# A change to a kernel

A Trainium2 kernel in raw Bass. Each change is traced through the code before it is run; then its result is given, and at the end why.

## The inputs

The reference program's inputs, by name, type and shape:

~~~text
x: float32 [8, 128, 256]
ctx_2048: float32 [8, 128, 256]
g_xattn: float32 [2]
g_ffn: float32 [2]
L0_xattn_ssm_kernel: float32 [16, 256]
L0_xattn_D: float32 [16]
L0_ffn_base_W: float32 [256, 256]
L0_ffn_router_W: float32 [32, 256]
L0_ffn_A: float32 [64, 256]
L0_ffn_B: float32 [256, 64]
L0_ffn_biases: float32 [64]
L1_xattn_wq: float32 [256, 256]
L1_xattn_bq: float32 [256]
L1_xattn_wkv: float32 [512, 256]
L1_xattn_bkv: float32 [512]
L1_xattn_wp: float32 [256, 256]
L1_xattn_bp: float32 [256]
L1_ffn_gate: float32 [8, 256]
L1_ffn_expert_bias: float32 [8]
L1_ffn_w1: float32 [8, 128, 256]
L1_ffn_w2: float32 [8, 256, 128]
L1_ffn_w3: float32 [8, 128, 256]
L1_ffn_shared_w1: float32 [128, 256]
L1_ffn_shared_w2: float32 [256, 128]
L1_ffn_shared_w3: float32 [128, 256]
~~~

## The kernel

This version passes the check below. Parts that the changes do not touch are left out, as marked.

~~~python
from contextlib import ExitStack
import concourse.bass as bass
from concourse import mybir
F32 = mybir.dt.float32
BF16 = mybir.dt.bfloat16
ALU = mybir.AluOpType
ACT = mybir.ActivationFunctionType
AX = mybir.AxisListType
P = 128
VW = 32
NB = 8
DM = 256
NH0, HD0 = 16, 8
NL = DM // P
NH1, HD1 = 16, 16
NR, RP, TOPK = 64, 2, 8
NE, HID = 8, 128
GT = 4
NG = NB // GT
# ... lines 20 to 24 left out
GONE = -3.0e38
FULL = 3.0e38
NS = 14
D_AT, BIAS_AT = 0, NH0
# ... lines 29 to 32 left out
ROWS = G_AT + 4
class Steps:
    def __init__(self, eng, sem):
        self.eng, self.sem, self.n = eng, sem, 0
    def mark(self, ins):
        ins.then_inc(self.sem, 1)
        self.n += 1
    def wait(self):
        self.eng.wait_ge(self.sem, self.n)
def build(nc, x, ctxr, kpad, consts, rows, cols, wff, bt, wkv, wqp, gate, w1, w3, w2, sw1, sw3, sw2, out):
    with ExitStack() as ctx:
        def sb(name, shape, dt=F32):
            return ctx.enter_context(nc.sbuf_tensor(name, shape, dt))
        def sem(name):
            return ctx.enter_context(nc.semaphore(name))
        PS = ctx.enter_context(nc.psum_tensor("PS", [P, 8, 512], F32))
        X = sb("X", [P, NB, DM])
        CT = sb("CT", [P, NL, NB, P])
# ... lines 51 to 54 left out
        CON = sb("CON", [P, 2 * P + 8])
        ROW = sb("ROW", [P, ROWS])
# ... lines 57 to 59 left out
        WKV = sb("WKV", [P, NL, 2 * DM])
        WQP = sb("WQP", [P, 4, DM])
        IDB = sb("IDB", [P, P], BF16)
        TG = sb("TG", [P, 4])
        MV = sb("MV", [P, NB, 2])
        ST6 = sb("ST6", [P, NB, 6])
# ... lines 66 to 71 left out
        SWPB = sb("SWPB", [P, DM])
        BPG = sb("BPG", [P, DM])
        ONES = sb("ONES", [P, P])
        SM = sb("SM", [P, 512])
        I = CON[:, 0:P]
# ... lines 77 to 92 left out
        FE = t(2 * 32).rearrange("p (a n) -> p a n", a=2)
        FE1 = t(2 * 32).rearrange("p (a n) -> p a n", a=2)
        FS = t(2 * 32).rearrange("p (a n) -> p a n", a=2)
        FL = t(2 * NR).rearrange("p (a n) -> p a n", a=2)
        FR = t(2 * NR).rearrange("p (a n) -> p a n", a=2)
        FSP = t(2 * NR).rearrange("p (a n) -> p a n", a=2)
        FM8 = t(2 * 8).rearrange("p (a n) -> p a n", a=2)
        FSUM = t(2)
        FRS = t(2)
        FMG = t(2 * NR).rearrange("p (a n) -> p a n", a=2)
# ... lines 103 to 106 left out
        W1 = t(NL * NE * HID, BF16).rearrange("p (k e n) -> p k e n", k=NL, e=NE)
        W3 = t(NL * NE * HID, BF16).rearrange("p (k e n) -> p k e n", k=NL, e=NE)
        W2 = t(NE * DM, BF16).rearrange("p (e n) -> p e n", e=NE)
        SW1 = t(NL * HID).rearrange("p (k n) -> p k n", k=NL)
        SW3 = t(NL * HID).rearrange("p (k n) -> p k n", k=NL)
        SW2 = t(DM)
        GW = t(NL * NE).rearrange("p (k n) -> p k n", k=NL)
        HST = t(512)
        XPB = t(NB * DM).rearrange("p (b d) -> p b d", b=NB)
        t = carve(R2)
        WQI = t(4 * DM, BF16).rearrange("p (w k n) -> p w k n", w=2, k=NL)
# ... lines 118 to 130 left out
        AQ = t(2 * DM, BF16).rearrange("p (a d) -> p a d", a=2)
        AQT = t(2 * DM, BF16).rearrange("p (a k n) -> p a k n", a=2, k=NL)
        AQH = t(2 * DM).rearrange("p (a c n) -> p a c n", a=2, c=2)
# ... lines 134 to 142 left out
        XBT = t(2 * NL * 512, BF16).rearrange("p (a k n) -> p a k n", a=2, k=NL)
        Q0 = t(2 * DM).rearrange("p (a d) -> p a d", a=2)
        Y = t(2 * DM).rearrange("p (a d) -> p a d", a=2)
# ... lines 146 to 149 left out
        MZT = t2(NG * NL * 512).rearrange("p (g k n) -> p g k n", g=NG, k=NL)
        HS = t(2 * 512).rearrange("p (a n) -> p a n", a=2)
        HT = t(2 * 512, BF16).rearrange("p (a n) -> p a n", a=2)
        AM, AS, AR = SM[:, 0:8], SM[:, 8:16], SM[:, 16:24]
# ... lines 154 to 178 left out
        wev = sem("wev")
        swp = sem("swp")
        ktr, kev = sem("ktr"), sem("kev")
        vtr, vev = sem("vtr"), sem("vev")
        isum = sem("isum")
        x1 = sem("x1")
        f_ln, f_rs, f_z = sem("f_ln"), sem("f_rs"), sem("f_z")
        f_tr, f_zt, f_mm = sem("f_tr"), sem("f_zt"), sem("f_mm")
        f_ex, f_rt, f_mt, f_me, f_lo, x2 = (sem("f_ex"), sem("f_rt"), sem("f_mt"), sem("f_me"), sem("f_lo"),
                                            sem("x2"))
        ones_s = sem("ones_s")
        v_ones = sem("v_ones")
        xpb = sem("xpb")
        a_ln, a_rs, a_z, a_zq = sem("a_ln"), sem("a_rs"), sem("a_z"), sem("a_zq")
        a_tr, a_zt, a_mm, a_q0, a_qt, a_q = (sem("a_tr"), sem("a_zt"), sem("a_mm"), sem("a_q0"), sem("a_qt"),
                                             sem("a_q"))
        a_s, a_mx, a_sub, a_et, a_ex, a_pv = (sem("a_s"), sem("a_mx"), sem("a_sub"), sem("a_et"), sem("a_ex"),
                                              sem("a_pv"))
        o_pe, o_nt = sem("o_pe"), sem("o_nt")
        o_n, o_q, o_tr, o_ev, o_mm, o_y, x3 = (sem("o_n"), sem("o_q"), sem("o_tr"), sem("o_ev"), sem("o_mm"),
                                               sem("o_y"), sem("x3"))
        m_ln, m_rs, m_z, m_tr, m_zt, m_gl, m_ge, m_gt = (sem("m_ln"), sem("m_rs"), sem("m_z"), sem("m_tr"),
                                                         sem("m_zt"), sem("m_gl"), sem("m_ge"), sem("m_gt"))
        e_xb, e_tr, e_td, e_h, e_si, e_ht, e_acc = (sem("e_xb"), sem("e_tr"), sem("e_td"), sem("e_h"),
# ... lines 203 to 208 stand in the diff
        MGT = 2 * GT + 4
        block = ctx.enter_context(nc.Block())
        def pool_has(h):
            return h % 2 == 1 and h < 13
        def dve_sums(n):
            return n % 4 == 3
        def products(eng, a, h):
            k = CT[:, a, :, HD0 * h:HD0 * h + HD0]
# ... lines 217 to 224 stand in the diff
            for n in range(len(TC) - 1):
                lo, hi = TC[n], TC[n + 1]
                src = bass.AP(kpad.tensor, lo * 384, [[1, P], [384, hi - lo], [1, 2 * P]])
                sp.dma_start(T[:, lo:hi, :], src).then_inc(L["k%d" % n], 16)
            sp.dma_start(WKV[:, :, :], wkv).then_inc(L["wkv"], 16)
# ... lines 230 to 232 left out
            for name, dst, src in (("gate", GW, gate), ("sw1", SW1, sw1), ("sw3", SW3, sw3)):
                sp.dma_start(dst, src).then_inc(L[name], 16)
            sp.dma_start(SW2, sw2).then_inc(L["sw2"], 16)
            for b in range(NB):
                sp.wait_ge(x4, b + 1)
                sp.dma_start(out[b], X[:, b, :]).then_inc(stored, 16)
            sp.wait_ge(stored, 16 * NB)
        @block.gpsimd
        def _(pool):
            nc.gpsimd.memset(ONES[:, :], 1.0).then_inc(ones_s, 1)
# ... lines 243 to 245 left out
            def sums(n):
# ... lines 247 to 253 left out
                nc.gpsimd.tensor_tensor(SUM[:, n % 2, :, n // 2, :], A2[:, m % 2, :, 0, :], A2[:, m % 2, :, 1, :],
                                        ALU.add).then_inc(sum_p, 1)
# ... lines 256 to 265 left out
            for name, dst, src in (("w1", W1, w1), ("w3", W3, w3), ("w2", W2, w2)):
                pool.dma_start(dst, src).then_inc(L[name], 16)
            pool.wait_ge(prep, PREP)
            def block_keys(b):
                if b == 0:
# ... lines 271 to 279 stand in the diff
            def bias_rows(b):
                pool.wait_ge(x2, b + 1)
                nc.gpsimd.tensor_tensor(XPB[:, b, :], X[:, b, :], BPG[:, :], ALU.add).then_inc(xpb, 1)
            def finish(b):
                pool.wait_ge(o_y, b + 1)
                nc.gpsimd.tensor_tensor(Y[:, b % 2, :], Y[:, b % 2, :], SWPB[:, :], ALU.mult).then_inc(o_sc, 1)
                pool.wait_ge(o_sc, b + 1)
                nc.gpsimd.tensor_tensor(X[:, b, :], Y[:, b % 2, :], XPB[:, b, :], ALU.add).then_inc(x3, 1)
            def expert_rows(u):
                g, e = divmod(u, NE)
                pool.wait_ge(m_gt, MGT * (g + 1))
                if u >= 2:
                    pool.wait_ge(e_tr, u - 1)
                for j in range(GT):
                    b = GT * g + j
# ... lines 295 to 312 stand in the diff
        def _(act):
            act.dma_start(X[:, :, :], x).then_inc(L["x"], 16)
            act.dma_start(CON[:, :], consts).then_inc(L["con"], 16)
            act.dma_start(ROW[:, :], rows.to_broadcast([P, ROWS])).then_inc(L["row"], 16)
# ... lines 317 to 319 left out
            nc.scalar.activation(TG[:, :], ROW[:, G_AT:G_AT + 4], ACT.Tanh).then_inc(gates, 1)
            nc.scalar.preload_act_table_set("natural_log_exp_and_others")
            act.wait_ge(ones_s, 2)
            def rstd(sem_in, count, lo, hi, done, base):
# ... lines 324 to 327 left out
                nc.scalar.activation(RS[:, lo:hi], LNV[:, lo:hi], ACT.Exp, scale=-0.5).then_inc(done, 1)
# ... lines 329 to 339 left out
            def keys_out(u):
                g, c = divmod(u, 2)
                act.wait_ge(ktr, u + 1)
                nc.scalar.activation(KT[:, c, GT * g:GT * g + GT, :],
                                     PS[:, 4, :].rearrange("p (b m) -> p b m", b=GT),
                                     ACT.Identity, bias=COL[:, 2 + c:3 + c]).then_inc(kev, 1)
# ... lines 346 to 352 left out
            def f_exp(b):
                act.wait_ge(f_mm, b + 1)
                nc.scalar.activation(FE[:, b % 2, :], PS[:, 6 + b % 2, 0:32], ACT.Exp, scale=-1.0
                                     ).then_inc(f_ex, 1)
            def f_mev(b):
                act.wait_ge(f_mt, b + 1)
                nc.scalar.activation(FMT[0:NR, b % 2, :], PS[0:NR, 2 + b % 2, 0:P], ACT.Copy, scale=LORA
                                     ).then_inc(f_me, 1)
            def a_rstd(b):
                rstd(a_ln, 2 * (b + 1), b, b + 1, a_rs, 2 * b)
            def a_zq_(b):
                act.wait_ge(a_z, 5 * (b + 1))
                nc.scalar.activation(AQ[:, b % 2, :], AT_[:, b % 2, :], ACT.Copy, bias=-ROUND).then_inc(a_zq, 1)
# ... lines 366 to 380 stand in the diff
                nc.scalar.activation(ET[:, b % 2, 4 * k:4 * k + 4, :],
                                     PS[:, 4 + k % 2, :].rearrange("p (h n) -> p h n", h=4), ACT.Exp
                                     ).then_inc(a_ex, 1)
# ... lines 384 to 386 left out
            def o_q_(b):
                act.wait_ge(o_n, 6 * (b + 1))
                nc.scalar.activation(OQ[:, b % 2, :], OT_[:, b % 2, :], ACT.Copy, bias=-ROUND).then_inc(o_q, 1)
            def o_y_(b):
                act.wait_ge(o_mm, b + 1)
                if b >= 2:
                    act.wait_ge(x3, b - 1)
                nc.scalar.activation(Y[:, b % 2, :], PS[:, 6, P:P + DM], ACT.Copy, scale=OS[:, b:b + 1]
                                     ).then_inc(o_y, 1)
# ... lines 396 to 400 left out
            def m_rstd(b):
                rstd(m_ln, 2 * (b + 1), b, b + 1, m_rs, 2 * b)
            def m_zt_(b):
                act.wait_ge(m_tr, b + 1)
                nc.scalar.copy(MZT[:, b // GT, :, P * (b % GT):P * (b % GT) + P],
                               PS[:, 6, 0:DM].rearrange("p (k n) -> p k n", k=NL)).then_inc(m_zt, 1)
            def m_ge_(g):
                act.wait_ge(m_gl, g + 1)
                if g >= 1:
# ... lines 410 to 439 stand in the diff
                if s >= 1:
                    a_exp(s - 1, 0)
                if s >= 5:
                    m_rstd(s - 5)
# ... lines 444 to 462 left out
                if s + 3 < NB:
                    a_zq_(s + 3)
                if s >= 5:
                    m_zt_(s - 5)
            m_ge_(0)
            for b in range(NB - 2, NB):
                m_rstd(b - 2)
                o_q_(b)
# ... lines 471 to 488 stand in the diff
            st = Steps(dve, ln0)
            st_z = Steps(dve, z0)
            def toeplitz(h):
                if h in TC:
                    dve.wait_ge(L["k%d" % TC.index(h)], 16)
                V_.scalar_tensor_tensor(T[:, h, 0:P], J, ROW[:, D_AT + h:D_AT + h + 1], T[:, h, 0:P],
                                        ALU.mult, ALU.add).then_inc(toep, 1)
# ... lines 496 to 575 left out
            def values_out(b):
                if b == 0:
                    dve.wait_ge(v_ones, 2)
                dve.wait_ge(vtr, b + 1)
                V_.tensor_tensor(V[:, b, :, 0:16], PS[:, 5, 0:DM].rearrange("p (h d) -> p h d", h=NH1),
                                 ROW[:, BV_AT:BV_AT + DM].rearrange("p (h d) -> p h d", h=NH1), ALU.add
                                 ).then_inc(vev, 1)
            def stats(b, s):
                s.mark(V_.bn_stats(ST6[:, b, :], X[:, b, :]))
                s.wait()
                s.mark(V_.bn_aggr(MV[:, b, :], ST6[:, b, :]))
            s_ln, s_rt, s_z = Steps(dve, f_ln), Steps(dve, f_rt), Steps(dve, f_z)
# ... lines 588 to 623 stand in the diff
                                        ALU.add).then_inc(x2, 1)
            s_al, s_az, s_on = Steps(dve, a_ln), Steps(dve, a_z), Steps(dve, o_n)
            def a_stats(b, k):
                if k == 0:
                    dve.wait_ge(x2, b + 1)
                    s_al.mark(V_.bn_stats(ST6[:, b, :], X[:, b, :]))
                else:
                    s_al.wait()
                    s_al.mark(V_.bn_aggr(MV[:, b, :], ST6[:, b, :]))
            def a_quant(b, k):
                a, s = b % 2, s_az
                s.wait()
# ... lines 636 to 661 left out
            def o_norm(b, k):
                a, s = b % 2, s_on
                o = PS[:, 7, :].rearrange("p (h d) -> p h d", h=NH1)
                s.wait()
# ... lines 666 to 675 left out
                elif k == 4:
                    s.mark(V_.reciprocal(OR[:, b:b + 1], OS[:, b:b + 1]))
                else:
                    if b >= 2:
                        dve.wait_ge(o_q, b - 1)
                    s.mark(V_.tensor_scalar(OT_[:, a, :], O[:, a, :], OR[:, b:b + 1], ROUND, ALU.mult, ALU.add))
# ... lines 682 to 688 stand in the diff
                    s_ml.mark(V_.bn_aggr(MV[:, b, :], ST6[:, b, :]))
            def m_rows(b):
                dve.wait_ge(m_rs, 2 * (b + 1))
                V_.tensor_scalar(MX[:, b, :], X[:, b, :], MV[:, b, 0:1], RS[:, b:b + 1], ALU.subtract, ALU.mult
                                 ).then_inc(m_z, 1)
            def m_gates(g):
# ... lines 695 to 697 left out
                s.wait()
                s.mark(V_.reciprocal(GS[:, :, :], GE1[:, :, :]))
                s.wait()
                s.mark(V_.tensor_tensor(GL[:, :, 0:NE], GS[:, :, :],
                                        ROW[:, EB_AT:EB_AT + NE].unsqueeze(1).to_broadcast([P, GT, NE]), ALU.add))
                s.wait()
                for j in range(GT):
                    s.mark(V_.max(GM[:, j, :], GL[:, j, :]))
                s.wait()
                for j in range(GT):
                    s.mark(V_.match_replace(GR[:, j, :], GM[:, j, :], GL[:, j, :], GONE))
# ... lines 709 to 749 stand in the diff
                if norm:
                    o_norm(s - 2, 1)
                if now:
                    a_max(s, 1)
                if norm:
# ... lines 755 to 769 left out
                if new:
                    a_quant(s + 3, 2)
                if moe:
                    m_stats(s - 4, 0)
                if new:
                    a_quant(s + 3, 3)
                if moe:
# ... lines 777 to 810 stand in the diff
                        b = GT * g + j
                        V_.scalar_tensor_tensor(X[:, b, :], PS[:, j // 2, DM * (j % 2):DM * (j % 2) + DM],
                                                TG[:, 3:4], X[:, b, :], ALU.mult, ALU.add).then_inc(x4, 1)
        @block.tensor
        def _(pe):
            M = nc.tensor.matmul
            TR = nc.tensor.transpose
# ... lines 818 to 825 left out
            def convolve(h):
# ... lines 827 to 832 left out
                M(PS[:, (2 * h) % 4, :], T[:, h, 0:P], KV[:, 0, h, :], start=True, stop=True).then_inc(conv, 1)
                M(PS[:, (2 * h + 1) % 4, :], T[:, h, P:2 * P], KV[:, 0, h, :], start=True, stop=False)
                M(PS[:, (2 * h + 1) % 4, :], T[:, h, 0:P], KV[:, 1, h, :], start=False, stop=True).then_inc(conv, 1)
            pe.wait_ge(L["con"], 16)
            convolve(0)
            convolve(1)
            q_transposes()
# ... lines 840 to 855 stand in the diff
                else:
                    pe.wait_ge(v_dg, 3)
                for k in range(NL):
                    ins = M(PS[:, 5, 0:DM], CT[:, k, b, :], WKV[:, k, DM:2 * DM],
                            start=(k == 0), stop=(k == NL - 1))
                ins.then_inc(vtr, 1)
# ... lines 862 to 869 left out
            pe.wait_ge(v_dg, 2)
            pe.wait_ge(ones_s, 1)
# ... lines 872 to 874 left out
            def turn_sums(b):
                if b == 0:
                    pe.wait_ge(sum_d, sum(dve_sums(n) for n in range(2 * NH0)))
                    pe.wait_ge(sum_p, sum(not dve_sums(n) for n in range(2 * NH0)))
                    pe.wait_ge(prod, 2 * NH0)
                if b >= 2:
                    pe.wait_ge(x1, b - 1)
                for a in range(NL):
                    ins = TR(PS[:, b % 2, P * a:P * a + P], SUM[:, a, b, :, :].rearrange("p h j -> p (h j)"), I)
                ins.then_inc(isum, 1)
            def f_transpose(b):
                pe.wait_ge(f_z, b + 1)
                if b >= 2:
                    pe.wait_ge(f_me, b - 1)
                for k in range(NL):
                    ins = TR(PS[:, 2 + b % 2, P * k:P * k + P], FZ[:, b % 2, P * k:P * k + P], I)
                ins.then_inc(f_tr, 1)
            def f_dense(b):
                pe.wait_ge(f_zt, b + 1)
                if b >= 2:
                    pe.wait_ge(x2, b - 1)
                for k in range(NL):
                    ins = M(PS[:, 6 + b % 2, 0:352], FZT[:, b % 2, k, :], WFF[:, k, :],
                            start=(k == 0), stop=(k == NL - 1))
                ins.then_inc(f_mm, 1)
            def f_mid_t(b):
                pe.wait_ge(f_rt, FRT * (b + 1))
                TR(PS[0:NR, 2 + b % 2, 0:P], FMG[:, b % 2, :], I).then_inc(f_mt, 1)
            def f_lora(b):
                pe.wait_ge(f_me, b + 1)
                M(PS[:, 6 + b % 2, 96:352], FMT[0:NR, b % 2, :], BT[:, :], start=False, stop=True,
# ... lines 906 to 925 stand in the diff
                elif s >= 6:
# ... lines 927 to 952 stand in the diff
                    pe.wait_ge(a_q, 2 * (b + 1))
                pe.wait_ge(kbd, 2 * b + c + 1)
                if b >= 1:
                    pe.wait_ge(a_sub, 2 * (b - 1) + c + 1)
                elif c == 0:
                    pe.wait_ge(x1, NB)
                else:
                    pe.wait_ge(f_me, NB)
                for n in range(2):
                    ins = M(PS[:, 2 * c + n, :], AQH[:, b % 2, c, :],
                            KBD[:, b % 2, 8 * c + 4 * n:8 * c + 4 * n + 4, :].rearrange("p k m -> p (k m)"),
                            start=True, stop=True)
                ins.then_inc(a_s, 1)
# ... lines 966 to 972 stand in the diff
                    ins = TR(PS[:, 4 + k % 2, P * h:P * h + P], SS[:, b % 2, 4 * k + h, :], I)
                ins.then_inc(a_et, 1)
            def a_values(b, k):
                if b >= 1 and k == 0:
                    pe.wait_ge(o_n, 6 * (b - 1) + 2)
                elif k == 0:
                    pe.wait_ge(x2, NB)
                pe.wait_ge(a_ex, 4 * b + k + 1)
# ... lines 981 to 985 left out
            def o_rows(b):
                pe.wait_ge(o_pe, b + 1)
                for k in range(4):
                    ins = TR(PS[:, 7, P * k:P * k + P], OTS[:, b % 2, P * k:P * k + P], I)
                ins.then_inc(o_nt, 1)
            def o_transpose(b):
                pe.wait_ge(o_q, b + 1)
                if b + 5 < NB:
                    pe.wait_ge(a_q, 2 * (b + 6))
                elif b < NB - 1:
                    chain_free(b + 3)
                else:
                    pe.wait_ge(m_zt, NB - 3)
                for k in range(NL):
                    at = 64 * k
                    ins = TR(PS[:, 6, at:at + 64].bitcast(BF16), OQ[:, b % 2, P * k:P * k + P], IDB[:, :])
                ins.then_inc(o_tr, 1)
            def o_project(b):
                pe.wait_ge(o_ev, b + 1)
                for k in range(NL):
# ... lines 1006 to 1019 stand in the diff
                    pe.wait_ge(o_y, b + 3)
                else:
                    pe.wait_ge(m_zt, b)
                for k in range(NL):
                    ins = TR(PS[:, 6, P * k:P * k + P], MX[:, b, P * k:P * k + P], I)
                ins.then_inc(m_tr, 1)
            def m_logits(g):
                if g == 0:
                    pe.wait_ge(L["gate"], 16)
                pe.wait_ge(m_zt, GT * (g + 1))
                for j in range(GT):
                    for k in range(NL):
                        ins = M(PS[:, 6, NE * j:NE * j + NE], MZT[:, g, k, P * j:P * j + P], GW[:, k, :],
                                start=(k == 0), stop=(k == NL - 1))
                ins.then_inc(m_gl, 1)
            for s in range(NB + 1):
# ... lines 1036 to 1057 left out
                if s + 1 < NB:
                    a_scores(s + 1, 1)
                if s >= 3:
                    o_project(s - 3)
                if s >= 1:
                    a_values(s - 1, 2)
# ... lines 1064 to 1073 stand in the diff
                    pe.wait_ge(e_td, u)
                else:
                    pe.wait_ge(o_n, 6 * (NB - 1) + 2)
                for k in range(NL):
                    for j in range(GT):
# ... lines 1079 to 1133 stand in the diff
    import concourse.bacc as bacc
    from concourse.bass_utils import run_bass_kernel_spmd
    def chunks(w):
# ... lines 1137 to 1172 left out
~~~

## The check

Each version is built for the chip and then run in the instruction-level simulator with its race detector on. The run must end, and the outputs must be finite and agree with the reference within bounds. A version can fail by a data race, a semaphore race, a deadlock, NaN or inf, wrong values, a read of memory that it has not written, or a refusal by the build. The simulator fills memory that was never written with NaN and refuses most reads of bytes that still belong to an earlier tile.

## Change 1, to the kernel above

~~~diff
--- before.py
+++ after.py
@@ -203,6 +203,7 @@
                                                     sem("e_si"), sem("e_ht"), sem("e_acc"))
         o_sc = sem("o_sc")
         v_dg = sem("v_dg")
+        y_d, x3_d = sem("y_d"), sem("x3_d")
         x4, stored = sem("x4"), sem("stored")
         PREP = 15
         FRT = 8
@@ -217,8 +218,12 @@
             return eng.tensor_tensor(KV[:, a, h, :].rearrange("p (b i j) -> p b i j", b=NB, i=8),
                                      k.unsqueeze(3).to_broadcast([P, NB, 8, 8]),
                                      k.unsqueeze(2).to_broadcast([P, NB, 8, 8]), ALU.mult)
+        def a_bank(b):
+            return 4 if b < 2 else 6
         TC = [0, 2, 6, 10, NH0]
         UNITS = NG * (NE + 1)
+        def expert(v):
+            return v - v // (NE + 1) - 1
         @block.sync
         def _(sp):
             sp.dma_start(CT[:, :, :, :], ctxr).then_inc(L["ctx"], 16)
@@ -271,9 +276,9 @@
                     pool.wait_ge(kev, 2)
                 if b == GT:
                     pool.wait_ge(kev, 2 * NG)
-                if b >= 2:
-                    pool.wait_ge(a_s, 2 * (b - 1))
                 for c in range(2):
+                    if b >= 2:
+                        pool.wait_ge(a_s, 2 * (b - 2) + c + 1)
                     nc.gpsimd.tensor_tensor(KBD[:, b % 2, 8 * c:8 * c + 8, :],
                                             KT[:, c, b, :].unsqueeze(1).to_broadcast([P, 8, P]),
                                             MASK.unsqueeze(2).to_broadcast([P, 8, P]), ALU.mult).then_inc(kbd, 1)
@@ -295,18 +300,19 @@
                     nc.gpsimd.tensor_scalar(XB[:, u % 2, j, :], MX[:, b, :], GG[:, b, e:e + 1], 1.0,
                                             ALU.mult, ALU.mult).then_inc(e_xb, 1)
             pool.wait_ge(isum, NB)
+            block_keys(0)
+            block_keys(1)
             for b in range(NB):
+                bias_rows(b)
+            pool.wait_ge(v_dg, 3)
+            for b in range(2, NB):
                 block_keys(b)
-                bias_rows(b)
-                if b == 0:
-                    pool.wait_ge(v_dg, 3)
                 if b >= 5:
                     finish(b - 5)
-            for b in range(NB - 5, NB - 1):
+            for b in range(NB - 5, NB - 2):
                 finish(b)
             expert_rows(0)
             expert_rows(1)
-            finish(NB - 1)
             for u in range(2, NG * NE):
                 expert_rows(u)
         @block.scalar
@@ -366,15 +372,15 @@
             def a_zt_(b):
                 act.wait_ge(a_tr, b + 1)
                 nc.scalar.copy(AQT[:, b % 2, :, :],
-                               PS[:, 6, 0:P].bitcast(BF16).rearrange("p (k n) -> p k n", k=NL)).then_inc(a_zt, 1)
+                               PS[:, a_bank(b), 0:P].bitcast(BF16).rearrange("p (k n) -> p k n", k=NL)).then_inc(a_zt, 1)
             def a_q0_(b):
                 act.wait_ge(a_mm, b + 1)
-                nc.scalar.activation(Q0[:, b % 2, :], PS[:, 6, P:P + DM], ACT.Copy, scale=AS[:, b:b + 1]
+                nc.scalar.activation(Q0[:, b % 2, :], PS[:, a_bank(b), P:P + DM], ACT.Copy, scale=AS[:, b:b + 1]
                                      ).then_inc(a_q0, 1)
             def a_q_(b):
                 act.wait_ge(a_qt, b + 1)
                 for c in range(2):
-                    nc.scalar.activation(AQH[:, b % 2, c, :], PS[:, 6, P * c:P * c + P], ACT.Identity,
+                    nc.scalar.activation(AQH[:, b % 2, c, :], PS[:, a_bank(b), P * c:P * c + P], ACT.Identity,
                                          bias=COL[:, c:c + 1], scale=WS[:, c:c + 1]).then_inc(a_q, 1)
             def a_exp(b, k):
                 act.wait_ge(a_et, 4 * b + k + 1)
@@ -410,30 +416,27 @@
                     act.wait_ge(m_gt, MGT * g)
                 nc.scalar.activation(GE[:, :, :], PS[:, 6, 0:GT * NE].rearrange("p (b n) -> p b n", b=GT), ACT.Exp,
                                      scale=-1.0).then_inc(m_ge, 1)
-            for s in range(NB + 2):
+            keys_out(0)
+            keys_out(1)
+            for s in range(NB + 3):
                 if 1 <= s <= NB:
                     f_evac(s - 1)
-                if s >= 2:
-                    f_mev(s - 2)
                 if s < NB:
                     f_rstd(s)
                 if 1 <= s <= NB:
                     f_exp(s - 1)
-                if s < 2 * NG:
-                    keys_out(s)
-                if s == NB:
-                    a_rstd(0)
-                    a_zq_(0)
-            a_rstd(1)
-            a_zt_(0)
-            a_zq_(1)
-            a_q0_(0)
-            a_rstd(2)
-            a_q_(0)
-            a_zt_(1)
-            a_q0_(1)
-            a_q_(1)
-            a_zq_(2)
+                if s in (5, 7):
+                    keys_out((s - 1) // 2)
+                if s >= NB:
+                    a_rstd(s - NB)
+                if 2 <= s <= NB + 1:
+                    f_mev(s - 2)
+                if s > NB:
+                    a_zt_(s - NB - 1)
+                    a_q0_(s - NB - 1)
+                    a_q_(s - NB - 1)
+                if s >= NB:
+                    a_zq_(s - NB)
             for s in range(NB + 1):
                 if s + 2 < NB:
                     a_zt_(s + 2)
@@ -471,18 +474,15 @@
                 o_ev_(b)
                 o_y_(b)
                 m_zt_(b - 2)
+            for b in range(NB - 2, NB):
+                m_rstd(b)
+                m_zt_(b)
+            m_ge_(1)
             for v in range(UNITS):
                 act.wait_ge(e_h, 2 * v + 1)
                 if v >= 2:
                     act.wait_ge(e_ht, v - 1)
-                nc.scalar.activation(HS[:, v % 2, :], PS[:, 2 + v % 2, :], ACT.Silu).then_inc(e_si, 1)
-                if v == 2:
-                    m_rstd(NB - 2)
-                    m_rstd(NB - 1)
-                    m_zt_(NB - 2)
-                    m_zt_(NB - 1)
-                if v == 4:
-                    m_ge_(1)
+                nc.scalar.activation(HS[:, v % 2, :], PS[:, 2 + 2 * (v % 2), :], ACT.Silu).then_inc(e_si, 1)
         @block.vector
         def _(dve):
             V_ = nc.vector
@@ -588,36 +588,43 @@
             def f_x1(b):
                 dve.wait_ge(isum, b + 1)
                 V_.tensor_tensor(X[:, b, :], X[:, b, :], PS[:, b % 2, 0:DM], ALU.add).then_inc(x1, 1)
-                dve.wait_ge(x1, b + 1)
-                stats(b, s_ln)
+            def f_stats(b, k):
+                if k == 0:
+                    dve.wait_ge(x1, b + 1)
+                    s_ln.mark(V_.bn_stats(ST6[:, b, :], X[:, b, :]))
+                else:
+                    s_ln.wait()
+                    s_ln.mark(V_.bn_aggr(MV[:, b, :], ST6[:, b, :]))
             def f_z_(b):
                 dve.wait_ge(f_rs, 2 * (b + 1))
                 if b >= 2:
                     dve.wait_ge(f_tr, b - 1)
                 s_z.mark(V_.tensor_scalar(FZ[:, b % 2, :], X[:, b, :], MV[:, b, 0:1], RS[:, b:b + 1],
                                           ALU.subtract, ALU.mult))
-            def f_route(b):
+            def f_route(b, k):
                 a, s = b % 2, s_rt
-                dve.wait_ge(f_ex, b + 1)
-                s.mark(V_.tensor_scalar(FE1[:, a, :], FE[:, a, :], 1.0, None, ALU.add))
                 s.wait()
-                s.mark(V_.reciprocal(FS[:, a, :], FE1[:, a, :]))
-                s.wait()
-                s.mark(V_.tensor_tensor(FL[:, a, :].rearrange("p (r c) -> p r c", c=RP),
-                                        FS[:, a, :].unsqueeze(2).to_broadcast([P, NR // RP, RP]),
-                                        ROW[:, BIAS_AT:BIAS_AT + NR].rearrange("p (r c) -> p r c", c=RP), ALU.add))
-                s.wait()
-                s.mark(V_.max(FM8[:, a, :], FL[:, a, :]))
-                s.wait()
-                s.mark(V_.match_replace(FR[:, a, :], FM8[:, a, :], FL[:, a, :], GONE))
-                s.wait()
-                s.mark(V_.scalar_tensor_tensor(FSP[:, a, :], FR[:, a, :], GONE, FL[:, a, :], ALU.is_equal, ALU.mult,
-                                               accum_out=FSUM[:, a:a + 1]))
-                s.wait()
-                s.mark(V_.reciprocal(FRS[:, a:a + 1], FSUM[:, a:a + 1]))
-                s.wait()
-                s.mark(V_.scalar_tensor_tensor(FMG[:, a, :], PS[:, 6 + a, 32:96], FRS[:, a:a + 1],
-                                               FSP[:, a, :], ALU.mult, ALU.mult))
+                if k == 0:
+                    dve.wait_ge(f_ex, b + 1)
+                    s.mark(V_.tensor_scalar(FE1[:, a, :], FE[:, a, :], 1.0, None, ALU.add))
+                elif k == 1:
+                    s.mark(V_.reciprocal(FS[:, a, :], FE1[:, a, :]))
+                elif k == 2:
+                    s.mark(V_.tensor_tensor(FL[:, a, :].rearrange("p (r c) -> p r c", c=RP),
+                                            FS[:, a, :].unsqueeze(2).to_broadcast([P, NR // RP, RP]),
+                                            ROW[:, BIAS_AT:BIAS_AT + NR].rearrange("p (r c) -> p r c", c=RP), ALU.add))
+                elif k == 3:
+                    s.mark(V_.max(FM8[:, a, :], FL[:, a, :]))
+                elif k == 4:
+                    s.mark(V_.match_replace(FR[:, a, :], FM8[:, a, :], FL[:, a, :], GONE))
+                elif k == 5:
+                    s.mark(V_.scalar_tensor_tensor(FSP[:, a, :], FR[:, a, :], GONE, FL[:, a, :], ALU.is_equal,
+                                                   ALU.mult, accum_out=FSUM[:, a:a + 1]))
+                elif k == 6:
+                    s.mark(V_.reciprocal(FRS[:, a:a + 1], FSUM[:, a:a + 1]))
+                else:
+                    s.mark(V_.scalar_tensor_tensor(FMG[:, a, :], PS[:, 6 + a, 32:96], FRS[:, a:a + 1],
+                                                   FSP[:, a, :], ALU.mult, ALU.mult))
             def f_out(b):
                 dve.wait_ge(f_lo, b + 1)
                 V_.scalar_tensor_tensor(X[:, b, :], PS[:, 6 + b % 2, 96:352], TG[:, 2:3], X[:, b, :], ALU.mult,
@@ -682,7 +689,10 @@
             s_ml, s_mg = Steps(dve, m_ln), Steps(dve, m_gt)
             def m_stats(b, k):
                 if k == 0:
-                    dve.wait_ge(x3, b + 1)
+                    if b < NB - 2:
+                        dve.wait_ge(x3, b + 1)
+                    else:
+                        dve.wait_ge(x3_d, b - NB + 3)
                     s_ml.mark(V_.bn_stats(ST6[:, b, :], X[:, b, :]))
                 else:
                     s_ml.wait()
@@ -709,41 +719,57 @@
                 s.wait()
                 s.mark(V_.scalar_tensor_tensor(GG[:, GT * g:GT * g + GT, :], GR[:, :, 0:NE], GONE, GS[:, :, :],
                                                ALU.is_equal, ALU.mult))
-            for s in range(NB + 2):
-                if s < NB:
+            for s in range(NB + 3):
+                new, route, end = s < NB, 2 <= s <= NB + 1, s >= 3
+                if route:
+                    f_route(s - 2, 0)
+                if new:
                     f_x1(s)
-                if s >= 2:
-                    f_out(s - 2)
-                if s < NB:
+                if route:
+                    f_route(s - 2, 1)
+                if new:
+                    f_stats(s, 0)
+                if route:
+                    f_route(s - 2, 2)
+                if new:
+                    f_stats(s, 1)
+                if route:
+                    f_route(s - 2, 3)
+                if end:
+                    f_out(s - 3)
+                if route:
+                    f_route(s - 2, 4)
+                if new:
+                    values_out(s)
+                if route:
+                    f_route(s - 2, 5)
+                if new:
                     f_z_(s)
-                if s < NB:
-                    values_out(s)
-                if 1 <= s <= NB:
-                    f_route(s - 1)
+                if route:
+                    f_route(s - 2, 6)
                 if s == NB - 1:
                     a_stats(0, 0)
                     a_stats(0, 1)
-                    a_stats(1, 0)
-                    a_stats(1, 1)
-                if s == NB:
-                    for k in range(5):
-                        a_quant(0, k)
-            a_stats(2, 0)
-            a_quant(1, 0)
-            a_stats(2, 1)
-            for k in range(1, 5):
-                a_quant(1, k)
-            for k in range(5):
-                a_quant(2, k)
+                if s >= NB:
+                    a_quant(s - NB, 0)
+                    a_quant(s - NB, 1)
+                if route:
+                    f_route(s - 2, 7)
+                if s >= NB:
+                    a_quant(s - NB, 2)
+                    a_stats(s - NB + 1, 0)
+                    a_quant(s - NB, 3)
+                    a_stats(s - NB + 1, 1)
+                    a_quant(s - NB, 4)
             for s in range(NB + 2):
-                now, norm, new, moe = s < NB, s >= 2, s + 3 < NB, 4 <= s
+                now, norm, new, moe = s < NB, s >= 2, s + 3 < NB, s >= 4
                 if now:
                     a_max(s, 0)
-                if new:
+                if new and s >= 1:
                     a_stats(s + 3, 0)
                 if now:
                     a_subtract(s, 0)
-                if new:
+                if new and s >= 1:
                     a_stats(s + 3, 1)
                 if norm:
                     o_norm(s - 2, 0)
@@ -777,34 +803,39 @@
                     m_stats(s - 4, 1)
                 if new:
                     a_quant(s + 3, 4)
-            dve.wait_ge(ones_s, 3)
-            m_gates(0)
+            def finish(b):
+                dve.wait_ge(o_y, b + 1)
+                V_.tensor_tensor(Y[:, b % 2, :], Y[:, b % 2, :], SWPB[:, :], ALU.mult).then_inc(y_d, 1)
+                dve.wait_ge(xpb, b + 1)
+                dve.wait_ge(y_d, b - NB + 3)
+                V_.tensor_tensor(X[:, b, :], Y[:, b % 2, :], XPB[:, b, :], ALU.add).then_inc(x3_d, 1)
             def turned(u):
                 dve.wait_ge(e_tr, u + 1)
                 V_.tensor_copy(XBT[:, u % 2, :, :], PS[:, 7, :].bitcast(BF16).rearrange("p (k n) -> p k n", k=NL)
                                ).then_inc(e_td, 1)
+            dve.wait_ge(ones_s, 3)
+            m_gates(0)
+            finish(NB - 2)
+            m_stats(NB - 2, 0)
+            m_rows(NB - 3)
+            m_stats(NB - 2, 1)
             turned(0)
-            m_rows(NB - 3)
+            finish(NB - 1)
+            m_stats(NB - 1, 0)
+            m_stats(NB - 1, 1)
+            m_rows(NB - 2)
+            m_rows(NB - 1)
+            m_gates(1)
             for v in range(UNITS):
                 g, e = divmod(v, NE + 1)
-                u = NE * g + e
-                if e < NE and u + 1 < NG * NE:
-                    turned(u + 1)
+                if v >= 1 and (v + 1) % (NE + 1) and v + 1 < UNITS:
+                    turned(expert(v + 1))
                 dve.wait_ge(e_h, 2 * v + 2)
                 dve.wait_ge(e_si, v + 1)
                 if v >= 2:
                     dve.wait_ge(e_acc, v - 1)
-                dst = HT[:, v % 2, :] if e < NE else HST
-                V_.tensor_tensor(dst, HS[:, v % 2, :], PS[:, 4 + v % 2, :], ALU.mult).then_inc(e_ht, 1)
-                if v == 1:
-                    for b in range(NB - 2, NB):
-                        m_stats(b, 0)
-                        m_stats(b, 1)
-                if v == 2:
-                    m_rows(NB - 2)
-                    m_rows(NB - 1)
-                if v == 4:
-                    m_gates(1)
+                dst = HT[:, v % 2, :] if e >= 1 else HST
+                V_.tensor_tensor(dst, HS[:, v % 2, :], PS[:, 3 + 2 * (v % 2), :], ALU.mult).then_inc(e_ht, 1)
                 if e == NE:
                     dve.wait_ge(e_acc, v + 1)
                     for j in range(GT):
@@ -840,16 +871,17 @@
             for h in range(2, NH0):
                 convolve(h)
             pe.wait_ge(L["wkv"], 16)
-            def keys(u):
+            def keys(u, k):
                 g, c = divmod(u, 2)
-                if u >= 1:
-                    pe.wait_ge(kev, u)
-                else:
-                    pe.wait_ge(wev, 1)
-                for k in range(NL):
-                    ins = M(PS[:, 4, :], WKV[:, k, P * c:P * c + P],
-                            CT[:, k, GT * g:GT * g + GT, :], start=(k == 0), stop=(k == NL - 1))
-                ins.then_inc(ktr, 1)
+                if k == 0:
+                    if u >= 1:
+                        pe.wait_ge(kev, u)
+                    else:
+                        pe.wait_ge(wev, 1)
+                ins = M(PS[:, 4, :], WKV[:, k, P * c:P * c + P],
+                        CT[:, k, GT * g:GT * g + GT, :], start=(k == 0), stop=(k == NL - 1))
+                if k == NL - 1:
+                    ins.then_inc(ktr, 1)
             def values(b):
                 if b >= 1:
                     pe.wait_ge(vev, b)
@@ -906,20 +938,6 @@
                   skip_group_check=True).then_inc(f_lo, 1)
             pe.wait_ge(L["wff"], 16)
             pe.wait_ge(L["bt"], 16)
-            for s in range(NB + 2):
-                if s < NB:
-                    turn_sums(s)
-                    values(s)
-                if 1 <= s <= NB:
-                    f_transpose(s - 1)
-                if s >= 2:
-                    f_mid_t(s - 2)
-                if s < 2 * NG:
-                    keys(s)
-                if 1 <= s <= NB:
-                    f_dense(s - 1)
-                if s >= 2:
-                    f_lora(s - 2)
             def chain_free(s):
                 if s == NB + 1:
                     pe.wait_ge(m_ge, 1)
@@ -927,26 +945,30 @@
                     pe.wait_ge(m_zt, s - 5)
                 elif s >= 4:
                     pe.wait_ge(o_y, s - 3)
-                elif s >= -1:
+                elif s >= 1:
                     pe.wait_ge(a_q, 2 * (s + 2))
+                elif s == 0:
+                    pe.wait_ge(x2, NB - 1)
+                elif s == -1:
+                    pe.wait_ge(a_q, 2)
                 else:
-                    pe.wait_ge(x2, NB - 1)
+                    pe.wait_ge(kev, 2 * NG)
             def a_transpose(b):
                 pe.wait_ge(a_zq, b + 1)
                 chain_free(b - 2)
                 for k in range(NL):
-                    ins = TR(PS[:, 6, 64 * k:64 * k + 64].bitcast(BF16), AQ[:, b % 2, P * k:P * k + P], IDB[:, :])
+                    ins = TR(PS[:, a_bank(b), 64 * k:64 * k + 64].bitcast(BF16), AQ[:, b % 2, P * k:P * k + P], IDB[:, :])
                 ins.then_inc(a_tr, 1)
             def a_project(b):
                 pe.wait_ge(a_zt, b + 1)
                 for k in range(NL):
-                    ins = M(PS[:, 6, P:P + DM], AQT[:, b % 2, k, :], WQI[:, 0, k, :], start=(k == 0),
+                    ins = M(PS[:, a_bank(b), P:P + DM], AQT[:, b % 2, k, :], WQI[:, 0, k, :], start=(k == 0),
                             stop=(k == NL - 1))
                 ins.then_inc(a_mm, 1)
             def a_q_transpose(b):
                 pe.wait_ge(a_q0, b + 1)
                 for c in range(2):
-                    ins = TR(PS[:, 6, P * c:P * c + P], Q0[:, b % 2, P * c:P * c + P], I)
+                    ins = TR(PS[:, a_bank(b), P * c:P * c + P], Q0[:, b % 2, P * c:P * c + P], I)
                 ins.then_inc(a_qt, 1)
             def a_scores(b, c):
                 if c == 0:
@@ -966,7 +988,7 @@
             def a_turn(b, k):
                 pe.wait_ge(a_sub, 2 * b + k // 2 + 1)
                 if b == 0:
-                    pe.wait_ge((kev, vev)[k % 2], (2 * NG, NB)[k % 2])
+                    pe.wait_ge((a_q, vev)[k % 2], (4, NB)[k % 2])
                 if 4 * b + k >= 2:
                     pe.wait_ge(a_ex, 4 * b + k - 1)
                 for h in range(4):
@@ -1006,14 +1028,38 @@
                     ins = M(PS[:, 6, P:P + DM], OQT[:, b % 2, k, :], WQI[:, 1, k, :], start=(k == 0),
                             stop=(k == NL - 1))
                 ins.then_inc(o_mm, 1)
-            a_transpose(0)
-            a_project(0)
-            a_q_transpose(0)
-            a_scores(0, 0)
-            a_transpose(1)
-            a_project(1)
+            keys(0, 0)
+            keys(0, 1)
+            keys(1, 0)
+            keys(1, 1)
+            turn_sums(0)
+            turn_sums(1)
+            for s in range(NB + 3):
+                if 1 <= s <= NB:
+                    f_transpose(s - 1)
+                if s < NB:
+                    values(s)
+                if s >= 3:
+                    f_lora(s - 3)
+                if 4 <= s < NB:
+                    keys(s // 2, s % 2)
+                if 1 <= s <= NB:
+                    f_dense(s - 1)
+                if 2 <= s + 1 < NB:
+                    turn_sums(s + 1)
+                if s > NB:
+                    a_project(s - NB - 1)
+                if s == NB + 2:
+                    a_scores(0, 0)
+                if 2 <= s <= NB + 1:
+                    f_mid_t(s - 2)
+                if s == NB:
+                    a_transpose(0)
+                if s > NB:
+                    a_q_transpose(s - NB - 1)
+                if s == NB + 1:
+                    a_transpose(1)
             a_scores(0, 1)
-            a_q_transpose(1)
             def m_transpose(b):
                 pe.wait_ge(m_z, b + 1)
                 if b < NB - 2:
@@ -1064,10 +1110,6 @@
                     a_values(s - 1, 3)
                 if s >= 5:
                     m_transpose(s - 5)
-            m_logits(0)
-            o_rows(NB - 1)
-            o_transpose(NB - 2)
-            o_project(NB - 2)
             def e_turn(u):
                 pe.wait_ge(e_xb, GT * (u + 1))
                 if u >= 1:
@@ -1079,55 +1121,59 @@
                         at = 256 * k + 64 * j
                         ins = TR(PS[:, 7, at:at + 64].bitcast(BF16), XB[:, u % 2, j, P * k:P * k + P], IDB[:, :])
                 ins.then_inc(e_tr, 1)
-            def e_hidden(v):
+            def e_hidden(v, n):
                 g, e = divmod(v, NE + 1)
-                u = NE * g + e
-                if e < NE:
-                    pe.wait_ge(e_td, u + 1)
-                for n, (w, s) in enumerate(((W1, SW1), (W3, SW3))):
-                    if v >= 2:
-                        pe.wait_ge((e_si, e_ht)[n], v - 1)
-                    for k in range(NL):
-                        lhs = w[:, k, e, :] if e < NE else s[:, k, :]
-                        rhs = XBT[:, u % 2, k, :] if e < NE else MZT[:, g, k, :]
-                        ins = M(PS[:, 2 + 2 * n + v % 2, :], lhs, rhs, start=(k == 0), stop=(k == NL - 1))
-                    ins.then_inc(e_h, 1)
+                if e >= 1 and n == 0:
+                    pe.wait_ge(e_td, expert(v) + 1)
+                if v >= 2:
+                    pe.wait_ge((e_si, e_ht)[n], v - 1)
+                elif n == 0 and v == 0:
+                    pe.wait_ge(a_sub, 2 * NB)
+                elif n == 0:
+                    pe.wait_ge(a_ex, 4 * NB)
+                w, sw = ((W1, SW1), (W3, SW3))[n]
+                for k in range(NL):
+                    lhs = w[:, k, e - 1, :] if e >= 1 else sw[:, k, :]
+                    rhs = XBT[:, expert(v) % 2, k, :] if e >= 1 else MZT[:, g, k, :]
+                    ins = M(PS[:, 2 + 2 * (v % 2) + n, :], lhs, rhs, start=(k == 0), stop=(k == NL - 1))
+                ins.then_inc(e_h, 1)
             def e_out(v):
                 g, e = divmod(v, NE + 1)
                 pe.wait_ge(e_ht, v + 1)
                 if e == 0 and g >= 1:
                     pe.wait_ge(x4, GT * g)
                 for j in range(GT):
-                    src = HT[:, v % 2, :] if e < NE else HST
+                    src = HT[:, v % 2, :] if e >= 1 else HST
                     ins = M(PS[:, j // 2, DM * (j % 2):DM * (j % 2) + DM], src[:, P * j:P * j + P],
-                            W2[:, e, :] if e < NE else SW2, start=(e == 0 and j % 2 == 0),
+                            W2[:, e - 1, :] if e >= 1 else SW2, start=(e == 0 and j % 2 == 0),
                             stop=(e == NE), skip_group_check=True)
                 ins.then_inc(e_acc, 1)
             for name in ("w1", "w3", "w2", "sw1", "sw3", "sw2"):
                 pe.wait_ge(L[name], 16)
-            pe.wait_ge(a_sub, 2 * NB)
-            pe.wait_ge(a_ex, 4 * NB)
+            o_rows(NB - 1)
+            m_logits(0)
+            o_transpose(NB - 2)
+            e_hidden(0, 0)
+            o_project(NB - 2)
             m_transpose(NB - 4)
+            e_hidden(0, 1)
+            o_transpose(NB - 1)
             e_turn(0)
-            o_transpose(NB - 1)
-            for v in range(UNITS + 1):
-                g, e = divmod(v, NE + 1)
-                u = NE * g + e
+            o_project(NB - 1)
+            m_transpose(NB - 3)
+            e_hidden(1, 0)
+            e_hidden(1, 1)
+            m_transpose(NB - 2)
+            m_transpose(NB - 1)
+            m_logits(1)
+            for v in range(1, UNITS + 1):
                 if v < UNITS:
-                    if v >= 1 and e < NE and u + 1 < NG * NE:
-                        e_turn(u + 1)
-                    e_hidden(v)
-                if v >= 1:
-                    e_out(v - 1)
-                if v == 0:
-                    o_project(NB - 1)
-                    m_transpose(NB - 3)
-                    e_turn(1)
-                if v == 2:
-                    m_transpose(NB - 2)
-                    m_transpose(NB - 1)
-                if v == 3:
-                    m_logits(1)
+                    if (v + 1) % (NE + 1) and v + 1 < UNITS:
+                        e_turn(expert(v + 1))
+                    if v >= 2:
+                        e_hidden(v, 0)
+                        e_hidden(v, 1)
+                e_out(v - 1)
 _OUT = ((8, 128, 256), "float32")
 def kernel(**inputs):
     import numpy as np
~~~

### Trace

1. Hunks in order.
- Two semaphores, `y_d` and `x3_d`; helpers `a_bank` (bank 4 for b<2, else 6) and `expert`.
- Pool: `block_keys` waits `a_s` per half; `block_keys(0)` and `(1)` come first, then all `bias_rows`; Pool finishes blocks 0..5 only.
- ACT: `a_zt_`, `a_q0_`, `a_q_` use `a_bank`; the first loop runs to s=10 and takes in the start of the a-phase; `keys_out` and `f_mev` move; Silu reads bank 2 or 4.
- DVE: `f_route` is cut into 8 pieces and interleaved; `finish(6)` and `finish(7)` are new; the expert loop is reordered, shared expert first, multiply reading bank 3 or 5.
- PE: `keys` is cut in two; the first loop is rebuilt with `a_project`, `a_transpose`, `a_q_transpose` inside it; `chain_free`, `a_turn` and the expert tail change.

2. Pool keys. Is KBD overwritten while scores read it? `block_keys(b)`, half c, waits `a_s >= 2*(b-2)+c+1`. The scores are issued (0,0), (0,1), (1,0) and so on, so for b=2, c=0 the value 1 means that scores (0,0) are complete. KBD slot 0, half 0, is then free. Removing the old `v_dg` wait ahead of `block_keys(1)` is covered: `isum >= 8` follows PE's `values(0)`, which itself waited `v_dg >= 3`.

3. `a_bank` hand-over. `a_transpose(0)` waits `kev 4` through `chain_free(-2)`, so bank 4 has been read by all `keys_out`. `a_transpose(1)` waits `a_q 2`; `a_transpose(2)` goes to bank 6 and waits `x2 7`, which covers f block 6, the last user of bank 6. `a_turn(0,0)` waits `a_q 4`. The banks agree.

4. First loop, early trip s=0. PE runs `keys(0)` and `keys(1)`, then `turn_sums(0)` and `turn_sums(1)`. ACT serves `keys_out(0)` and `keys_out(1)` before its loop, so `keys(1,0)`'s `kev >= 1` is met. DVE then runs `f_x1(0)`, the stats, `values_out(0)` and `f_z_(0)`; ACT gives `f_rs` by `f_rstd(0)`. No cycle there. `keys_out` now writes KT before the sums are waited for; KT's allocation is left out, so nothing is concluded from it.

5. Middle trip s=5. PE: `f_transpose(4)` needs `f_z 5` (DVE trip 4) and `f_me 3` (ACT trip 4); `f_lora(2)` needs `f_me 3`; `keys(2,1)` completes `ktr 3`; `f_dense(4)` needs `x2 3`, from DVE's `f_out(2)` after that `f_lora`. ACT's `f_exp(4)` gets `f_mm 5`, then `keys_out(2)` gets `ktr 3`. `f_mev(3)` waits `f_mt 4`, from PE's `f_mid_t(3)` later in the same trip. PE waits between these only for `x1` in `turn_sums(6)`, needing 5 and supplied by DVE trip 4. The trip flows.

6. Trip s=8. DVE's `a_quant(0,0)` needs ACT's `a_rstd(0)`, which follows `f_exp(7)`, which needs `f_dense(7)`. PE issues `f_dense(7)` before `f_mid_t(6)`, so DVE reaches `f_route(6,7)`, `f_mid_t(6)` runs and `f_mev(6)` runs. `a_zq_(0)` follows DVE's `a_quant(0,4)`, and PE's `a_transpose(0)` then gives `a_tr 1`. This trip also ends.

7. Trip s=9, where blocks of the two phases meet. PE's printed order:
- `f_lora(6)`, needing `f_me 7`, met by ACT trip 8.
- `if s > NB: a_project(s - NB - 1)`, that is `a_project(0)`, whose first line is `pe.wait_ge(a_zt, b + 1)`: `a_zt >= 1`.
- `if 2 <= s <= NB + 1: f_mid_t(s - 2)`, that is `f_mid_t(7)`, raising `f_mt` from 7 to 8.

ACT's printed order in the same trip (`f_evac`, `f_rstd` and `f_exp` have no turn, since s exceeds NB):
- `a_rstd(1)`.
- `if 2 <= s <= NB + 1: f_mev(s - 2)`, that is `f_mev(7)`, which begins `act.wait_ge(f_mt, b + 1)`: `f_mt >= 8`.
- `a_zt_(0)`, which raises `a_zt` to 1.

8. Does this close into a cycle? PE stands at `a_zt >= 1`. The only increment of `a_zt` is in `a_zt_`, and its first call is behind `f_mev(7)` on ACT. ACT stands at `f_mt >= 8`. `f_mid_t` adds one per block; after trip 8 the count is 7, and the eighth is behind `a_project(0)` on PE.
NB+1 is 9, so both guards do admit s=9. Could a queue step over a wait? The Trainium skill says ScalarE is strict FIFO, and that TensorE pulls only weight loads ahead while its matmuls start in program order. The transpose is a matmul, so `f_mid_t(7)` cannot pass the blocked projection. The printed old code had no such cycle: `a_project(0)` came after the loop holding every `f_mid_t`, and `a_zt_(0)` after every `f_mev`.

9. Could another path free it? DVE finishes `f_route(7)` at trip 9 and can give `f_rt 64`, but that is only what `f_mid_t(7)` waits for once PE reaches it. Neither `f_mt` nor `a_zt` is raised elsewhere in the printed lines, and no alternative increment appears in the changed code.

10. The remaining places, briefly. `finish(6)` on DVE: `o_y_(6)` waited `x3 5`, so Pool's earlier use of SWPB is ordered before it; `y_d` and `x3_d` count 1 and 2 as `b-5` asks. `o_y_(7)` needs `x3 6`, which Pool's `finish(5)` gives.
Experts: `e_hidden` writes banks 2+2*(v%2)+n; Silu reads 2 or 4 and the multiply reads 3 or 5, which match. `e_turn` and `turned` cover u=1..7 at v=1..7 and u=8..15 at v=9..16. At v=0, n=1 there is no wait of its own, but `a_sub 16` was waited just before on PE. HST's second write at v=9 waits `e_acc 8`, after `e_out(0)`. These hold.

11. Weighing. The step 7 cycle rests on two fixed program orders and fixed counts, so every schedule meets it, before any score or output exists. The hidden KT placement is the only other open question and cannot be ranked. The forecast is that PE and ACT stop at trip s=9, each waiting on the other, and the run does not end.

Verdict before the run: it deadlocks (chance of passing: 3 in 100).

### Result

The version deadlocked.

~~~text
DeadlockException: Deadlock detected!
simulate(): machine quiescent with 29 timeline(s) still parked — deadlock:
  core 0 I-1380: parked on SemWait { wait: SyncWait { sync_type: semaphore, id: 156, ant_name: Some("f_lo"), wait_mode: sem_ge_imm, wait_value: Some(8), wait_reg: None }, receive_overhead_ns: 7 }
  core 0 I-2170: parked on SemWait { wait: SyncWait { sync_type: semaphore, id: 166, ant_name: Some("a_zt"), wait_mode: sem_ge_imm, wait_value: Some(1), wait_reg: None }, receive_overhead_ns: 29 }
  core 0 I-266: parked on SemWait { wait: SyncWait { sync_type: semaphore, id: 157, ant_name: Some("x2"), wait_mode: sem_ge_imm, wait_value: Some(8), wait_reg: None }, receive_overhead_ns: 35 }
  core 0 I-549: parked on SemWait { wait: SyncWait { sync_type: semaphore, id: 154, ant_name: Some("f_mt"), wait_mode: sem_ge_imm, wait_value: Some(8), wait_reg: None }, receive_overhead_ns: 8 }
[cut]
~~~

## Trying a fix

Steps 7 and 8 found this fault: `a_zt` at least 1 is PE's wait in `a_project(0)`, and `f_mt` at least 8 is ACT's wait in `f_mev(7)`. The `f_lo` and `x2` waits for 8 are downstream; the message is cut. `f_mid_t(7)` must precede the projection.

~~~diff
--- before.py
+++ after.py
@@ -1048,10 +1048,10 @@
                 if 2 <= s + 1 < NB:
                     turn_sums(s + 1)
+                if 2 <= s <= NB + 1:
+                    f_mid_t(s - 2)
                 if s > NB:
                     a_project(s - NB - 1)
                 if s == NB + 2:
                     a_scores(0, 0)
-                if 2 <= s <= NB + 1:
-                    f_mid_t(s - 2)
                 if s == NB:
                     a_transpose(0)
~~~

Only trip 9 changes order. `f_mid_t(7)` needs `f_rt` at 64, which DVE reaches after ACT's `a_rstd(1)`; `f_mev(7)` and `a_zt_(0)` then release `a_project(0)`. Bank 3 is apart from bank 4, and no count changes. Trip 10 and the printed tail trace through. The remaining risk is a hidden fault: `keys_out(0)` and `keys_out(1)` write `KT` earlier, and its placement is left out. Chance of passing: 76 in 100.

The patched version passed the check.

The run confirms that the deadlock is gone and that no second fault shows in the check; the patched version was not run on a chip. The patch cures the cycle and leaves every wait and count as it was. It gives up one placement of the change: `a_project(0)` now stands behind the `f_rt` wait of `f_mid_t(7)`. By the printed waits, moving `a_zt_(0)` ahead of `f_mev(7)` on ACT would also break this cycle; that was not run.

## Why change 1 failed

Two engines deadlock when each stands at a wait whose increment the other has placed behind its own wait; it is enough that one of them gives its increment first. The rule comes from the code's orders, with a skill page: ScalarE is strict FIFO, and TensorE starts matmuls in program order, pulling only weight loads ahead. Before the change, `a_project(0)` on PE stood behind every `f_mid_t` and `a_zt_(0)` on ACT behind every `f_mev`, although `a_rstd(0)` and `a_zq_(0)` already ran inside ACT's loop. A chip would therefore hang too (not run).

The trace in hindsight. The forecast was right. Steps 7 and 8 decided it: they name both waits, the counts and the trip, and the message prints the same pair. Step 9's claim that nothing else raises `f_mt` or `a_zt` agrees with the printed lines.

Step 10 gives too weak a reason for "Pool's earlier use of SWPB is ordered before it": `x3` 5 shows only `finish(4)` complete, which frees Y slot 0; Pool's `finish(5)` also reads SWPB and is not covered by that wait. The statement itself holds, because `m_stats(5, 0)` waits for `x3` 6 on DVE ahead of `finish(NB - 2)`. Its multiply only reads SWPB, as Pool's does, so those two need no order in any case.

The trace named no second fault. That `a_quant` needs `a_rstd`, as step 6 and the try say, rests on left-out lines. The open doubt about KT's placement rested on left-out lines; the deadlock does not settle it, while the patched version, with the same `keys_out` order, passed the check.

To carry over. When the prologue of a later phase is merged into an earlier phase's loop on several engines, write out the overlap trips per engine and check that no wait stands ahead of the increment which the other engine needs before it can supply that wait.
